# A change to a kernel

A Trainium2 kernel in raw Bass for eight cores. Each change is traced through the code before it is run; then its result is given, and at the end why.

## The inputs

From the reference program:

~~~python
kernel_name = 'mk_seq_postln_d1_jaxref_1024_f4214c'
def setup_inputs(seed: int = 0):
    np.random.seed(seed)
    _w = jnp.asarray
    def _L0_attn_setup():
        import jax, jax.numpy as jnp
        import numpy as np
        INV_SQRT2 = 0.7071067811865476
        def _haar_wavedec(x, level):
            details = []
            a = x
            for _ in range(level):
                e, o = (a[:, :, 0::2, :], a[:, :, 1::2, :])
                details.append((e - o) * INV_SQRT2)
                a = (e + o) * INV_SQRT2
            return [a] + details[::-1]
        def _haar_idwt_step(a, d):
            e = (a + d) * INV_SQRT2
            o = (a - d) * INV_SQRT2
            B, H, Lh, Dh = a.shape
            return jnp.stack([e, o], axis=3).reshape(B, H, 2 * Lh, Dh)
        key = jax.random.key(seed)
        ks = jax.random.split(key, 6)
        B, L, D, H, M = (8, 4096, 1024, 16, 3)
        Dh = D // H
        return {'query': jax.random.normal(ks[0], (B, L, D), jnp.float32), 'W_qkv': jax.random.normal(ks[1], (3 * D, D), jnp.float32) * 0.02, 'b_qkv': jnp.zeros((3 * D,), jnp.float32), 'W_out': jax.random.normal(ks[2], (D, D), jnp.float32) * 0.02, 'b_out': jnp.zeros((D,), jnp.float32), 'weight_q': jax.random.normal(ks[3], (H, M, Dh), jnp.float32), 'weight_v': jax.random.normal(ks[4], (H, M, Dh), jnp.float32)}
    _L0_attn_in = _L0_attn_setup()
    def _L0_ffn_setup():
        import jax, jax.numpy as jnp
        import numpy as np
        DIM = 1024
        HIDDEN = 3072
        SCALE = 1.0 / 127.0
        def _dequant(w_int, dtype):
            return w_int.astype(dtype) * jnp.asarray(SCALE, dtype)
        key = jax.random.key(seed)
        k_x, k_g, k_u, k_d = jax.random.split(key, 4)
        x = jax.random.normal(k_x, (4, 2048, DIM), dtype=jnp.float32)
        w_gate = jax.random.randint(k_g, (HIDDEN, DIM), -127, 128, dtype=jnp.int32)
        w_up = jax.random.randint(k_u, (HIDDEN, DIM), -127, 128, dtype=jnp.int32)
        w_down = jax.random.randint(k_d, (DIM, HIDDEN), -127, 128, dtype=jnp.int32)
        return {'x': x, 'w_gate': w_gate, 'w_up': w_up, 'w_down': w_down}
    _L0_ffn_in = _L0_ffn_setup()
    _d = {
        "L0_attn_query": _L0_attn_in["query"],
        "L0_attn_W_qkv": _L0_attn_in["W_qkv"],
        "L0_attn_b_qkv": _L0_attn_in["b_qkv"],
        "L0_attn_W_out": _L0_attn_in["W_out"],
        "L0_attn_b_out": _L0_attn_in["b_out"],
        "L0_attn_weight_q": _L0_attn_in["weight_q"],
        "L0_attn_weight_v": _L0_attn_in["weight_v"],
        "L0_ffn_w_gate": _L0_ffn_in["w_gate"],
        "L0_ffn_w_up": _L0_ffn_in["w_up"],
        "L0_ffn_w_down": _L0_ffn_in["w_down"],
    }
    _x0 = _d["L0_attn_query"]
    _d["L0_attn_query"] = jax.random.normal(jax.random.fold_in(jax.random.key(seed), 1), (2, 8192, 1024), dtype=_x0.dtype)
    del _x0
    return _d
~~~

## The kernel

This version passes the check below.

~~~python
import numpy as np
import concourse.bass as bass
import concourse.mybir as mybir
from concourse.bass_utils import run_bass_kernel_spmd
F32 = mybir.dt.float32
BF16 = mybir.dt.bfloat16
I32 = mybir.dt.int32
I8 = mybir.dt.int8
U8 = mybir.dt.uint8
AF = mybir.ActivationFunctionType
ALU = mybir.AluOpType
NCORES = 8
D = 1024
TOK = 2048
NCH = 8
NG = 4
TG = 512
HCN = 24
NQ = 12
S_DEQ = 1.0 / 127.0
S_DEQ2 = S_DEQ * S_DEQ
EPS = 1e-5
NT = 16
NY = 3
NINV = 6
NB = 32
C_L1 = 2.0 ** -1.5
C_L2 = 2.0 ** -3.0
C_L3 = 2.0 ** -4.5
BLOCKS = ([(0, 0), (1, 0), (0, 1), (1, 1)] + [(c, u) for c in range(2, NCH) for u in (0, 1)]
          + [(c, u) for c in range(NCH) for u in (2, 3)])
def _tiles(ap_):
    return ap_.rearrange("p (t i) -> p t i", i=128)
def _wout_bank(t, n):
    return (4 if t <= 6 else (4, 0, 2)[t % 3]) + n
def _down_bank(t, n):
    return (4, 2, 0)[(t % 8) % 3] + n
GU_ORDER = ("M5g", "N2g", "M5u", "N2u", "M1g", "M3g", "Q4g", "M1u", "M7g", "N6g", "M3u", "Q4u", "M7u", "N6u")
GU_A = {"g": 6, "u": 2}
GU_B = {"g": 7, "u": 3}
GU_C = {"g": 4, "u": 0}
GU_D = {"g": 5, "u": 1}
HO = tuple(range(0, 11)) + tuple(range(12, 23)) + (11, 23)
def _gu_done(j, name):
    return 14 * j + GU_ORDER.index(name) + 1
def _build_nc():
    nc = bass.Bass("TRN2", target_bir_lowering=False)
    xn_d = nc.dram_tensor("xn", [TOK, D], F32, kind="ExternalInput").ap()
    wq_d = nc.dram_tensor("wq", [NCH, 128, 8 * 128], F32, kind="ExternalInput").ap()
    wv_d = nc.dram_tensor("wv", [NCH, 128, 8 * 128], F32, kind="ExternalInput").ap()
    wo_d = nc.dram_tensor("wo", [NCH, 128, D], F32, kind="ExternalInput").ap()
    wgu_d = nc.dram_tensor("wgu", [NQ, 128, 8 * 512], I8, kind="ExternalInput").ap()
    wd_d = nc.dram_tensor("wd", [128, HCN * D], I8, kind="ExternalInput").ap()
    wfeat_d = nc.dram_tensor("wfeat", [128, NCH * 6], F32, kind="ExternalInput").ap()
    biasp_d = nc.dram_tensor("biasp", [128, NCH * 2], F32, kind="ExternalInput").ap()
    bout_d = nc.dram_tensor("bout", [1, D], F32, kind="ExternalInput").ap()
    y_d = nc.dram_tensor("y", [TOK, D], F32, kind="ExternalOutput").ap()
    AB = 212800
    _resv = nc.alloc_sbuf_tensor("resv", [128, AB], U8)
    BASE = nc.lookup_mloc(_resv).addr
    def at32(name, off, n):
        return nc.alloc_sbuf_tensor_at(name, [128, n], F32, offset=BASE + off).ap()
    def at16(name, off, n):
        return nc.alloc_sbuf_tensor_at(name, [128, n], BF16, offset=BASE + off).ap()
    cons = at32("t_cons", 0, 16)
    bias = at32("t_bias", 64, 16)
    bias3 = bias.rearrange("p (c k) -> p c k", k=2)
    wfeat = at32("t_wfeat", 128, 48)
    wf3 = wfeat.rearrange("p (c k) -> p c k", k=6)
    al3 = at32("t_alpha", 320, 24).rearrange("p (c k) -> p c k", k=3)
    ident = at16("t_ident", 448, 128)
    bst = at32("t_bst", 704, 2 * 12)
    mv = at32("t_mv", 832, 2 * 2)
    rs = at32("t_rs", 864, 2)
    bq8 = at32("t_bq", 896, NCH)
    bv8 = at32("t_bv", 928, NCH)
    o_h = 1024
    h = at16("t_h", o_h, HCN * 1024)
    xr = at32("t_xr", o_h, NT * D)
    wd = at16("t_wd", o_h + 49152, HCN * D)
    mix = at16("t_mix", o_h + 65536, NCH * TOK)
    o_x1T = o_h + 98304
    x1T = at16("t_x1T", o_x1T, NCH * 1024).rearrange("p (k t) -> p k t", t=1024)
    xbf = at16("t_xbf", o_x1T, 4 * D)
    o_x1n = o_x1T + 16384
    x1n = at16("t_x1n", o_x1n, NT * D)
    xh = at16("t_xh", o_x1n, 2 * NCH * 1024).rearrange("p (s k t) -> p s k t", k=NCH, t=1024)
    o_w = o_x1n + 32768
    wslot = [at16("t_w0", o_w, 7168), at16("t_w1", o_w + 14336, 7168)]
    slab = at16("t_slab", o_w, 16 * 1024)
    o_t = o_w + 28672
    tx = [at16(f"t_tx{i}", o_t + 4096 * i, 2048).rearrange("p (k t) -> p k t", t=TG) for i in range(3)]
    qb = at16("t_q", o_t + 4096, 4 * TG)
    pr = at16("t_p", o_t + 8192, 2 * 1024)
    o_s = o_t + 12288
    sg = [at32(f"t_sg{i}", o_s + 2048 * i, TG) for i in range(4)]
    a2 = at16("t_a2", o_s, 256).rearrange("p (t i) -> p t i", i=32)
    a1 = at16("t_a1", o_s + 512, 512).rearrange("p (t i) -> p t i", i=64)
    wo = at16("t_wo", o_s + 4096, NCH * D)
    yb = at32("t_yb", o_s + 8192, NY * D)
    haar = at16("t_haar", o_s + 20480, 128)
    assert o_s + 20480 + 256 <= AB
    def xblk(kb, gi):
        return x1T[:, 4 * kb:4 * kb + 4, TG * gi:TG * (gi + 1)]
    x_form = {"M5": xblk(1, 1), "N2": xblk(0, 0), "M1": tx[0], "M3": tx[1], "Q4": tx[2],
              "M7": xblk(1, 0), "N6": xblk(0, 1)}
    w_at = {"M5": 0, "M3": 1, "Q4": 2, "N6": 3, "M7": 4, "N2": 5, "M1": 6}
    def part(j, i):
        o = D * ((1, 2, 0), (0, 1, 2))[j // NQ][i // 2] + TG * (i % 2)
        return yb[:, o:o + TG]
    def w_form(j, m, u):
        o = 1024 * w_at[m] + 512 * u
        return wslot[j % 2][:, o:o + 512]
    pb = [nc.alloc_psum_tensor(f"pb{i}", [128, 512], F32).ap() for i in range(8)]
    S = nc.alloc_semaphore
    s_memset = S("memset")
    s_hdiag = S("haar_diagonals")
    s_haar = S("haar_matrix")
    s_warm = S("act_table_warm")
    s_ident = S("ident")
    s_alpha = S("alpha")
    s_wfeat = S("wfeat_load")
    s_bias = S("bias_load")
    s_x = [S(f"xload{t}") for t in range(NT)]
    s_cast = S("x_cast")
    s_hm = S("haar_mm")
    s_hev = S("haar_evicted")
    s_slab = [S(f"slab{i}") for i in range(16)]
    s_proj = S("proj")
    s_q = S("q_evicted")
    s_pv = S("qv_product")
    s_mix = S("mix_step")
    s_wo = [S(f"woload{i}") for i in range(NCH)]
    s_xb = [S(f"xresbias{t}") for t in range(NT)]
    s_wout = S("wout")
    s_y1 = S("y1")
    s_bn = S("bn_part")
    s_ag = S("bn_aggr")
    s_rs = S("rstd")
    s_x1 = S("x1n")
    s_tr = S("x1_transposed")
    s_x1T = S("x1T")
    s_xt = S("x_sum_dve")
    s_xp = S("x_sum_pool")
    s_wgu = [S(f"wgu{i}") for i in range(2)]
    s_wf = S("w_sum")
    s_gu = S("gate_up")
    s_p5 = S("m5_copy")
    s_cp = S("corner_copy")
    s_w = S("w_pre")
    s_z = S("z_copy")
    s_fin = S("gate_up_final")
    s_silu = S("silu")
    s_h = S("hidden")
    s_wd = S("wdload")
    s_dn = S("down")
    s_y2 = S("y2")
    s_yn = S("y_norm")
    s_yst = [S(f"ystore{i}") for i in range(NY)]
    def ybt(t):
        return yb[:, D * (t % NY):D * (t % NY + 1)]
    def xrt(t):
        return xr[:, D * t:D * (t + 1)]
    def xbft(t):
        return xbf[:, D * (t % 4):D * (t % 4 + 1)]
    def slabt(c, si):
        return slab[:, 1024 * (2 * c + si):1024 * (2 * c + si + 1)]
    def q_buf(b):
        return _tiles(qb[:, TG * (b % 4):TG * (b % 4 + 1)])
    def p_buf(c):
        return _tiles(pr[:, 1024 * (c % 2):1024 * (c % 2 + 1)])
    def sync_prog(e):
        def x_load(t):
            e.dma_start(out=xrt(t), in_=xn_d[128 * t:128 * (t + 1), :]).then_inc(s_x[t], 16)
        for t in range(4):
            x_load(t)
        e.dma_start(out=wfeat, in_=wfeat_d).then_inc(s_wfeat, 16)
        e.dma_start(out=bias, in_=biasp_d).then_inc(s_bias, 16)
        for t in range(4, 8):
            x_load(t)
        for c in range(2, 6):
            e.wait_ge(s_slab[2 * c + 1], 16)
            x_load(2 * c + 4)
            x_load(2 * c + 5)
        for t in range(NT):
            if t < NT - 1:
                e.wait_ge(s_yn, t + 1)
                e.dma_start(out=y_d[128 * t:128 * (t + 1), :], in_=ybt(NT + t)).then_inc(s_yst[(NT + t) % NY], 16)
            else:
                for n in range(2):
                    e.wait_ge(s_yn, t + 1 + n)
                    e.dma_start(out=y_d[128 * t:128 * (t + 1), TG * n:TG * (n + 1)],
                                in_=ybt(NT + t)[:, TG * n:TG * (n + 1)]).then_inc(s_yst[(NT + t) % NY], 16)
        for i in range(NY):
            n_st = len([t for t in range(NT) if (NT + t) % NY == i]) + (1 if (2 * NT - 1) % NY == i else 0)
            e.wait_ge(s_yst[i], 16 * n_st)
    def pool_prog(e):
        e.memset(cons[:, 0:1], EPS).then_inc(s_memset, 1)
        def slab_load(c):
            e.dma_start(out=slabt(c, 0), in_=wq_d[c]).then_inc(s_slab[2 * c], 16)
            e.dma_start(out=slabt(c, 1), in_=wv_d[c]).then_inc(s_slab[2 * c + 1], 16)
        def wo_load(kk):
            e.dma_start(out=wo[:, D * kk:D * (kk + 1)], in_=wo_d[kk]).then_inc(s_wo[kk], 16)
        def bias_add(t):
            e.wait_ge(s_x[t], 16)
            e.wait_ge(s_cast, t + 1)
            e.dma_start(out=xrt(t), in_=bout_d.to_broadcast([128, D]),
                        accum_op=ALU.add).then_inc(s_xb[t], 16)
        def wgu_load(j):
            w = wslot[j % 2]
            if j < 2:
                e.wait_ge(s_proj, (48, 60)[j])
            else:
                e.wait_ge(s_gu, _gu_done(j - 2, "Q4u"))
            e.dma_start(out=w[:, 0:3072], in_=wgu_d[j % NQ][:, 0:3072]).then_inc(s_wgu[j % 2], 16)
            if j >= 2:
                e.wait_ge(s_gu, _gu_done(j - 2, "N6u"))
            e.dma_start(out=w[:, 3072:4096], in_=wgu_d[j % NQ][:, 3072:4096]).then_inc(s_wgu[j % 2], 16)
        def x_sums(hh):
            e.wait_ge(s_x1T, 8 * (hh + 1))
            if hh == 0:
                e.wait_ge(s_mix, NINV * 16)
            else:
                e.wait_ge(s_gu, _gu_done(NQ - 1, "N6u"))
            e.tensor_tensor(out=tx[2], in0=xblk(1, 0), in1=xblk(0, 0), op=ALU.subtract).then_inc(s_xp, 1)
            e.wait_ge(s_xp, 3 * hh + 1)
            e.tensor_tensor(out=xblk(1, 0), in0=xblk(1, 0), in1=xblk(1, 1), op=ALU.add).then_inc(s_xp, 1)
            e.wait_ge(s_xt, 2 * hh + 2)
            e.tensor_tensor(out=xblk(0, 1), in0=xblk(0, 0), in1=xblk(0, 1), op=ALU.add).then_inc(s_xp, 1)
        e.dma_start(out=slabt(0, 0), in_=wq_d[0]).then_inc(s_slab[0], 16)
        e.memset(haar[:, 64:128], 0.0).then_inc(s_hdiag, 1)
        for k in range(2):
            e.wait_ge(s_hdiag, 1 + k)
            e.affine_select(out=haar[:, 64:128], in_=haar[:, 64:128], pattern=[[-1, 64]], compare_op=ALU.not_equal,
                            fill=1.0 - 2.0 * k, base=-64 * k, channel_multiplier=1).then_inc(s_hdiag, 1)
        e.wait_ge(s_x[1], 16)
        e.dma_start(out=slabt(0, 1), in_=wv_d[0]).then_inc(s_slab[1], 16)
        e.wait_ge(s_x[3], 16)
        slab_load(1)
        e.wait_ge(s_x[6], 16)
        for c in range(2, NCH):
            slab_load(c)
        e.memset(ident, 1.0).then_inc(s_ident, 1)
        e.wait_ge(s_ident, 1)
        e.affine_select(out=ident, in_=ident, pattern=[[-1, 128]], compare_op=ALU.is_equal, fill=0.0,
                        base=0, channel_multiplier=1).then_inc(s_ident, 1)
        for kk in range(NCH):
            wo_load(kk)
        for t in range(10):
            bias_add(t)
        wgu_load(0)
        for t in range(10, NT):
            bias_add(t)
        wgu_load(1)
        x_sums(0)
        for j in range(2, 2 * NQ):
            if j == NQ + 2:
                x_sums(1)
            wgu_load(j)
            if j < 6:
                q = j - 2
                e.wait_ge(s_wout, 2 * NT)
                e.wait_ge(s_x1, NT)
                e.dma_start(out=wd[:, 6 * D * q:6 * D * (q + 1)],
                            in_=wd_d[:, 6 * D * q:6 * D * (q + 1)]).then_inc(s_wd, 16)
    def tensor_prog(e):
        def haar_mm(t):
            e.wait_ge(s_cast, t + 1)
            for i in range(2):
                k = 2 * t + i
                if k >= 4:
                    e.wait_ge(s_hev, k - 3)
                for kk in range(4):
                    f = 128 * (4 * i + kk)
                    mm = e.matmul(pb[4 + k % 4][:, 128 * kk:128 * (kk + 1)], xbft(t)[:, f:f + 128], haar,
                                  start=True, stop=True, skip_group_check=True)
                mm.then_inc(s_hm, 1)
        def proj(b):
            c, u = BLOCKS[b]
            e.wait_ge(s_hev, 8 * (u + 1))
            for si in range(2):
                e.wait_ge(s_slab[2 * c + si], 16)
                if b >= 2:
                    if si == 0:
                        e.wait_ge(s_q, 4 * (b - 1))
                    else:
                        e.wait_ge(s_pv, 2 * (b - 1))
                for kk in range(8):
                    mm = e.matmul(pb[2 * (b % 2) + si], slabt(c, si)[:, 128 * kk:128 * (kk + 1)],
                                  xh[:, u // 2, kk, TG * (u % 2):TG * (u % 2 + 1)],
                                  start=(kk == 0), stop=(kk == 7))
                mm.then_inc(s_proj, 1)
        def wout_mm(t, n, ks):
            for kk in ks:
                mm = e.matmul(pb[_wout_bank(t, n)], mix[:, kk * TOK + 128 * t:kk * TOK + 128 * (t + 1)],
                              wo[:, D * kk + TG * n:D * kk + TG * (n + 1)],
                              start=(kk == 0), stop=(kk == 7), skip_group_check=True)
            return mm
        def wout(t):
            if t == 0:
                e.wait_ge(s_mix, NINV * 8)
                for kk in range(NCH):
                    e.wait_ge(s_wo[kk], 16)
            for n in range(2):
                if t == 0:
                    e.wait_ge(s_hev, 2 * NT)
                elif t <= 6:
                    e.wait_ge(s_y1, 2 * (t - 1) + n + 1)
                elif t <= 8:
                    e.wait_ge(s_q, 4 * (t + 24))
                    e.wait_ge(s_pv, 2 * (t + 24))
                else:
                    e.wait_ge(s_y1, 2 * (t - 3) + n + 1)
                if t == 8:
                    e.wait_ge(s_mix, NINV * 15)
                    wout_mm(t, n, range(7))
                else:
                    wout_mm(t, n, range(8)).then_inc(s_wout, 1)
            if t == 8:
                e.wait_ge(s_mix, NINV * 16)
                for n in range(2):
                    wout_mm(t, n, (7,)).then_inc(s_wout, 1)
        def transposes(t):
            e.wait_ge(s_x1, t + 1)
            if t >= 2:
                e.wait_ge(s_x1T, t - 1)
            else:
                e.wait_ge(s_hev, 2 * NT)
                e.wait_ge(s_ident, 2)
            if t in (8, 9):
                e.wait_ge(s_fin, 4 * NQ - 2)
                e.wait_ge(s_silu, 4 * NQ)
            o = pb[6 + t % 2].bitcast(BF16)
            for kk in range(8):
                mm = e.transpose(o[:, 128 * kk:128 * (kk + 1)], x1n[:, D * t + 128 * kk:D * t + 128 * (kk + 1)],
                                 ident)
            mm.then_inc(s_tr, 1)
        e.wait_ge(s_haar, 5)
        for t in range(4):
            haar_mm(t)
        proj(0)
        haar_mm(4)
        haar_mm(5)
        proj(1)
        haar_mm(6)
        haar_mm(7)
        for b in range(2, 16):
            proj(b)
            if b in (5, 7, 9, 11):
                haar_mm(b + 3)
                haar_mm(b + 4)
        for c in range(NCH):
            proj(16 + 2 * c)
            proj(17 + 2 * c)
            wout(c)
            if c >= 2:
                transposes(c - 2)
        for t in range(8, NT):
            wout(t)
            if t < 10:
                transposes(t - 2)
        def product(j, name):
            m, u = name[0:2], name[2]
            if m == "M5":
                bank, opens = GU_A[u], True
            elif m == "N2":
                bank, opens = GU_B[u], True
            elif m == "M3":
                bank, opens = GU_A[u], False
            elif m == "Q4":
                bank, opens = GU_B[u], False
            elif m == "N6":
                bank, opens = GU_D[u], False
            else:
                bank, opens = GU_C[u], False
            w = w_form(j, m, 0 if u == "g" else 1)
            x = x_form[m]
            for kk in range(4):
                mm = e.matmul(pb[bank], w[:, 128 * kk:128 * (kk + 1)], x[:, kk, :],
                              start=(opens and kk == 0), stop=(kk == 3), skip_group_check=True)
            mm.then_inc(s_gu, 1)
        def quad(j):
            hh, q = j // NQ, j % NQ
            if q == 0:
                e.wait_ge(s_x1T, 8 * (hh + 1))
                if hh == 1:
                    e.wait_ge(s_y2, 15)
            else:
                e.wait_ge(s_silu, 4 * j)
            e.wait_ge(s_wf, 3 * j + 2)
            product(j, "M5g")
            product(j, "N2g")
            if q == 0:
                if hh == 0:
                    e.wait_ge(s_y1, 30)
                else:
                    e.wait_ge(s_y2, 15)
            else:
                e.wait_ge(s_cp, 4 * j)
            product(j, "M5u")
            if q == 0 and hh == 1:
                e.wait_ge(s_y2, 16)
            product(j, "N2u")
            e.wait_ge(s_w, 2 * j + 1)
            e.wait_ge(s_wf, 3 * j + 3)
            if q == 0:
                e.wait_ge(s_xt, 2 * hh + 2)
            product(j, "M1g")
            product(j, "M3g")
            if q == 0:
                e.wait_ge(s_xp, 3 * hh + 1)
            product(j, "Q4g")
            e.wait_ge(s_w, 2 * j + 2)
            product(j, "M1u")
            if q == 0:
                e.wait_ge(s_xp, 3 * hh + 2)
            e.wait_ge(s_z, 2 * j + 1)
            product(j, "M7g")
            if q == 0:
                e.wait_ge(s_xp, 3 * hh + 3)
            product(j, "N6g")
            product(j, "M3u")
            product(j, "Q4u")
            e.wait_ge(s_z, 2 * j + 2)
            product(j, "M7u")
            product(j, "N6u")
        for hh in range(2):
            for q in range(NQ):
                quad(NQ * hh + q)
            if hh == 0:
                e.wait_ge(s_wd, 64)
            for tt in range(8):
                t = 8 * hh + tt
                for n in range(2):
                    if tt >= 3:
                        e.wait_ge(s_y2, 2 * (t - 3) + n + 1)
                    elif tt == 0 and n == 0:
                        e.wait_ge(s_silu, 4 * NQ * (hh + 1))
                    for i, hc in enumerate(HO):
                        if tt == 0 and n == 0:
                            if i == 0:
                                e.wait_ge(s_h, 4 * NQ * (hh + 1) - 4)
                            if i == HCN - 2:
                                e.wait_ge(s_h, 4 * NQ * (hh + 1))
                        mm = e.matmul(pb[_down_bank(t, n)],
                                      h[:, hc * 1024 + 128 * tt:hc * 1024 + 128 * (tt + 1)],
                                      wd[:, D * hc + TG * n:D * hc + TG * (n + 1)],
                                      start=(i == 0), stop=(i == HCN - 1))
                    mm.then_inc(s_dn, 1)
                if hh == 0 and tt < 4:
                    transposes(8 + 2 * tt)
                    transposes(9 + 2 * tt)
    def scalar_prog(e):
        e.wait_ge(s_memset, 1)
        e.activation(out=cons[:, 1:2], in_=cons[:, 0:1], func=AF.Copy, bias=0.0, scale=1.0).then_inc(s_warm, 1)
        def haar_evict(t):
            for i in range(2):
                k = 2 * t + i
                e.wait_ge(s_hm, k + 1)
                e.activation(out=xh[:, t // 8, 4 * i:4 * i + 4, 128 * (t % 8):128 * (t % 8 + 1)],
                             in_=_tiles(pb[4 + k % 4]), func=AF.Copy, bias=0.0, scale=1.0).then_inc(s_hev, 1)
        def q_evict(b):
            c = BLOCKS[b][0]
            e.wait_ge(s_proj, 2 * b + 1)
            if b >= 4:
                e.wait_ge(s_pv, 2 * (b - 3))
            src = _tiles(pb[2 * (b % 2)])
            dst = q_buf(b)
            e.activation(out=dst[:, :, 0:16], in_=src[:, :, 0:16], func=AF.Identity,
                         bias=bq8[:, c:c + 1], scale=al3[:, c, 0:1]).then_inc(s_q, 1)
            e.activation(out=dst[:, :, 16:32], in_=src[:, :, 16:32], func=AF.Copy,
                         bias=0.0, scale=al3[:, c, 1:2]).then_inc(s_q, 1)
            e.activation(out=dst[:, :, 32:64], in_=src[:, :, 32:64], func=AF.Copy,
                         bias=0.0, scale=al3[:, c, 2:3]).then_inc(s_q, 1)
            e.activation(out=dst[:, :, 64:128], in_=src[:, :, 64:128], func=AF.Copy,
                         bias=0.0, scale=C_L1).then_inc(s_q, 1)
        def rstd(L):
            e.wait_ge(s_ag, L + 1)
            e.activation(out=rs[:, L % 2:L % 2 + 1], in_=mv[:, 2 * (L % 2) + 1:2 * (L % 2) + 2], func=AF.Ln,
                         bias=cons[:, 0:1], scale=1.0).then_inc(s_rs, 1)
            e.wait_ge(s_rs, 2 * L + 1)
            e.activation(out=rs[:, L % 2:L % 2 + 1], in_=rs[:, L % 2:L % 2 + 1], func=AF.Exp,
                         bias=0.0, scale=-0.5).then_inc(s_rs, 1)
        def x1T_evict(t):
            e.wait_ge(s_tr, t + 1)
            e.activation(out=x1T[:, :, 128 * (t % 8):128 * (t % 8 + 1)],
                         in_=pb[6 + t % 2].bitcast(BF16).rearrange("p (k t) -> p k t", t=128),
                         func=AF.Copy, bias=0.0, scale=1.0).then_inc(s_x1T, 1)
        for t in range(4):
            haar_evict(t)
        e.wait_ge(s_alpha, 5)
        q_evict(0)
        haar_evict(4)
        haar_evict(5)
        q_evict(1)
        haar_evict(6)
        haar_evict(7)
        for b in range(2, 16):
            q_evict(b)
            if b in (5, 7, 9, 11):
                haar_evict(b + 3)
                haar_evict(b + 4)
        e.wait_ge(s_memset, 1)
        for c in range(NCH):
            q_evict(16 + 2 * c)
            q_evict(17 + 2 * c)
            rstd(c)
            if c >= 2:
                x1T_evict(c - 2)
        for t in range(8, NT):
            if t < 10:
                x1T_evict(t - 2)
            rstd(t)
        def m5_copy(j, i):
            e.wait_ge(s_gu, _gu_done(j, "M5" + "gu"[i]))
            if j == 0:
                e.wait_ge(s_wout, 2 * NT)
            elif j == NQ:
                e.wait_ge(s_yst[0], 32)
            else:
                e.wait_ge(s_w, 2 * j - 1 + i)
            e.activation(out=part(j, i), in_=pb[GU_A["gu"[i]]], func=AF.Copy, bias=0.0, scale=1.0).then_inc(s_p5, 1)
        def corner_copy(j, i):
            u = "gu"[i // 2]
            e.wait_ge(s_gu, _gu_done(j, ("M3", "Q4")[i % 2] + u))
            if j == 0:
                e.wait_ge(s_wout, 2 * NT)
            elif j == NQ:
                e.wait_ge(s_yst[1 + i // 2], 48)
            else:
                e.wait_ge(s_fin, 4 * j - 3 + (1, 0, 3, 2)[i])
                if i >= 2:
                    e.wait_ge(s_h, 4 * j - 5 + i)
            e.activation(out=part(j, 2 + i), in_=pb[(GU_A, GU_B)[i % 2][u]], func=AF.Copy,
                         bias=0.0, scale=1.0).then_inc(s_cp, 1)
        def z_copy(j, i):
            u = "gu"[i]
            e.wait_ge(s_gu, _gu_done(j, "M1" + u))
            if i == 1 and j > 0:
                e.wait_ge(s_h, 4 * j)
            if j == 0:
                e.wait_ge(s_y1, 32 - 4 * i)
            elif j == NQ:
                e.wait_ge(s_y2, 16)
            e.activation(out=pb[GU_D[u]], in_=pb[GU_C[u]], func=AF.Copy, bias=0.0, scale=-1.0).then_inc(s_z, 1)
        def silu(j, i, bank):
            if j > 0:
                e.wait_ge(s_h, 4 * (j - 1) + i + 1)
            e.activation(out=sg[i], in_=pb[bank], func=AF.Silu, bias=0.0, scale=S_DEQ).then_inc(s_silu, 1)
        for hh in range(2):
            for q in range(NQ):
                j = NQ * hh + q
                m5_copy(j, 0)
                m5_copy(j, 1)
                z_copy(j, 0)
                corner_copy(j, 0)
                silu(j, 0, GU_A["g"])
                corner_copy(j, 1)
                z_copy(j, 1)
                silu(j, 1, GU_B["g"])
                e.wait_ge(s_fin, 4 * j + 1)
                silu(j, 2, GU_C["g"])
                corner_copy(j, 2)
                e.wait_ge(s_fin, 4 * j + 2)
                silu(j, 3, GU_D["g"])
                corner_copy(j, 3)
            for tt in range(8):
                if hh == 0 and tt < 4:
                    x1T_evict(8 + 2 * tt)
                    x1T_evict(9 + 2 * tt)
                rstd(NT + 8 * hh + tt)
    def vector_prog(e):
        def cast(t):
            e.wait_ge(s_x[t], 16)
            if t >= 4:
                e.wait_ge(s_hm, 2 * (t - 3))
            e.tensor_copy(xbft(t), xrt(t)).then_inc(s_cast, 1)
        def alphas():
            e.wait_ge(s_wfeat, 16)
            for j, cst in ((0, C_L3), (1, C_L3), (2, C_L2)):
                e.scalar_tensor_tensor(out=al3[:, :, j], in0=wf3[:, :, j], scalar=cst,
                                       in1=wf3[:, :, 3 + j], op0=ALU.mult, op1=ALU.mult).then_inc(s_alpha, 1)
            e.wait_ge(s_bias, 16)
            e.tensor_scalar(out=bv8, in0=bias3[:, :, 1], scalar1=8.0, scalar2=None,
                            op0=ALU.mult).then_inc(s_alpha, 1)
            e.wait_ge(s_alpha, 4)
            e.scalar_tensor_tensor(out=bq8, in0=bias3[:, :, 0], scalar=8.0, in1=al3[:, :, 0],
                                   op0=ALU.mult, op1=ALU.mult).then_inc(s_alpha, 1)
        def qv_product(b):
            c, u = BLOCKS[b]
            e.wait_ge(s_q, 4 * (b + 1))
            e.wait_ge(s_proj, 2 * b + 2)
            if 8 * (u // 2) + c >= 2:
                e.wait_ge(s_mix, NINV * (8 * (u // 2) + c - 1))
            dst = p_buf(c)[:, 4 * (u % 2):4 * (u % 2) + 4, :]
            vsrc = _tiles(pb[2 * (b % 2) + 1])
            qsrc = q_buf(b)
            e.scalar_tensor_tensor(out=dst[:, :, 0:16], in0=vsrc[:, :, 0:16], scalar=bv8[:, c:c + 1],
                                   in1=qsrc[:, :, 0:16], op0=ALU.add, op1=ALU.mult).then_inc(s_pv, 1)
            e.tensor_tensor(out=dst[:, :, 16:128], in0=vsrc[:, :, 16:128], in1=qsrc[:, :, 16:128],
                            op=ALU.mult).then_inc(s_pv, 1)
        def inverse(c, half):
            p = p_buf(c)
            n = NINV * (8 * half + c)
            e.wait_ge(s_pv, 2 * (BLOCKS.index((c, 2 * half + 1)) + 1))
            e.tensor_tensor(out=a2[:, :, 0:16], in0=p[:, :, 0:16], in1=p[:, :, 16:32],
                            op=ALU.add).then_inc(s_mix, 1)
            e.tensor_tensor(out=a2[:, :, 16:32], in0=p[:, :, 0:16], in1=p[:, :, 16:32],
                            op=ALU.subtract).then_inc(s_mix, 1)
            e.wait_ge(s_mix, n + 2)
            e.tensor_tensor(out=a1[:, :, 0:32], in0=a2, in1=p[:, :, 32:64], op=ALU.add).then_inc(s_mix, 1)
            e.tensor_tensor(out=a1[:, :, 32:64], in0=a2, in1=p[:, :, 32:64], op=ALU.subtract).then_inc(s_mix, 1)
            m = _tiles(mix[:, c * TOK + 1024 * half:c * TOK + 1024 * (half + 1)])
            e.wait_ge(s_mix, n + 4)
            e.tensor_tensor(out=m[:, :, 0:64], in0=a1, in1=p[:, :, 64:128], op=ALU.add).then_inc(s_mix, 1)
            e.tensor_tensor(out=m[:, :, 64:128], in0=a1, in1=p[:, :, 64:128], op=ALU.subtract).then_inc(s_mix, 1)
        def yt(L):
            return xrt(L) if L < NT else ybt(L)
        def stats(L, done):
            st = bst[:, 12 * (L % 2):12 * (L % 2 + 1)]
            for n in range(2):
                e.wait_ge(done, 2 * (L % NT) + n + 1)
                e.bn_stats(out=st[:, 6 * n:6 * (n + 1)], in_=yt(L)[:, TG * n:TG * (n + 1)]).then_inc(s_bn, 1)
            e.wait_ge(s_bn, 2 * L + 2)
            e.bn_aggr(out=mv[:, 2 * (L % 2):2 * (L % 2 + 1)], in_=st).then_inc(s_ag, 1)
        def normalise(L, dst, lo, hi, done):
            if lo == 0:
                e.wait_ge(s_rs, 2 * L + 2)
            e.tensor_scalar(out=dst, in0=yt(L)[:, lo:hi], scalar1=mv[:, 2 * (L % 2):2 * (L % 2) + 1],
                            scalar2=rs[:, L % 2:L % 2 + 1], op0=ALU.subtract, op1=ALU.mult).then_inc(done, 1)
        def x1_norm(t):
            normalise(t, x1n[:, D * t:D * (t + 1)], 0, D, s_x1)
        def y_norm(t):
            normalise(NT + t, ybt(NT + t), 0, D, s_yn)
        def w_sum(j, i):
            w = wslot[j % 2].rearrange("p (s f) -> p s f", f=1024)
            if i == 0:
                e.wait_ge(s_wgu[j % 2], 32 * (j // 2 + 1))
                if j >= 2:
                    e.wait_ge(s_gu, _gu_done(j - 2, "N6u"))
                e.tensor_tensor(out=w[:, 4:6], in0=w[:, 0:4:3], in1=w[:, 2:3].to_broadcast([128, 2, 1024]),
                                op=ALU.add).then_inc(s_wf, 1)
            elif i == 1:
                e.wait_ge(s_wf, 3 * j + 1)
                e.tensor_tensor(out=w[:, 0:4:3], in0=w[:, 0:4:3], in1=w[:, 1:2].to_broadcast([128, 2, 1024]),
                                op=ALU.add).then_inc(s_wf, 1)
            else:
                e.tensor_tensor(out=w[:, 6], in0=w[:, 1], in1=w[:, 2], op=ALU.subtract).then_inc(s_wf, 1)
        def x_sum(hh, i):
            e.wait_ge(s_x1T, 8 * (hh + 1))
            if hh == 1:
                e.wait_ge(s_gu, _gu_done(NQ - 1, "N6u"))
            e.tensor_tensor(out=tx[i], in0=xblk(0, i), in1=xblk(1, 1),
                            op=ALU.subtract if i else ALU.add).then_inc(s_xt, 1)
        def w_pre(j, i):
            u = "gu"[i]
            e.wait_ge(s_gu, _gu_done(j, "N2" + u))
            e.wait_ge(s_p5, 2 * j + 1 + i)
            if i == 0 and j > 0:
                e.wait_ge(s_silu, 4 * j)
            elif i == 1 and j > 0:
                e.wait_ge(s_h, 4 * j - 1)
            e.tensor_tensor(out=pb[GU_C[u]], in0=pb[GU_B[u]], in1=part(j, i), op=ALU.subtract).then_inc(s_w, 1)
        def final(j, i):
            u = "gu"[i // 2]
            e.wait_ge(s_gu, _gu_done(j, ("M7", "N6")[i % 2] + u))
            e.wait_ge(s_cp, 4 * j + 2 * (i // 2) + 2)
            bank = pb[(GU_C, GU_D)[i % 2][u]]
            e.tensor_tensor(out=bank, in0=bank, in1=part(j, 2 + 2 * (i // 2) + 1 - i % 2),
                            op=ALU.subtract).then_inc(s_fin, 1)
        def h_mult(j, i):
            hc = j % NQ + (0, NQ, 0, NQ)[i]
            gi = (1, 0, 0, 1)[i]
            e.wait_ge(s_silu, 4 * j + i + 1)
            if i < 2:
                e.wait_ge(s_cp, 4 * j + 3 + i)
                up = part(j, 4 + i)
            else:
                e.wait_ge(s_fin, 4 * j + i + 1)
                up = pb[(GU_C, GU_D)[i - 2]["u"]]
            e.tensor_tensor(out=h[:, hc * 1024 + gi * TG:hc * 1024 + (gi + 1) * TG],
                            in0=up, in1=sg[i], op=ALU.mult).then_inc(s_h, 1)
        def y1_add(t):
            e.wait_ge(s_xb[t], 16)
            for n in range(2):
                e.wait_ge(s_wout, 2 * t + n + 1)
                e.tensor_tensor(out=xrt(t)[:, TG * n:TG * (n + 1)], in0=pb[_wout_bank(t, n)],
                                in1=xrt(t)[:, TG * n:TG * (n + 1)], op=ALU.add).then_inc(s_y1, 1)
        def haar_matrix():
            sq = a1[:, 0:2, :]
            e.wait_ge(s_hdiag, 3)
            e.tensor_tensor(out=sq[:, 0], in0=haar[:, 64:128], in1=haar[:, 64:128], op=ALU.mult).then_inc(s_haar, 1)
            e.wait_ge(s_haar, 1)
            e.tensor_tensor(out=haar[:, 32:64], in0=sq[:, 0, 0:32], in1=sq[:, 0, 32:64],
                            op=ALU.subtract).then_inc(s_haar, 1)
            e.wait_ge(s_haar, 2)
            e.tensor_tensor(out=sq[:, 1, 0:32], in0=haar[:, 32:64], in1=haar[:, 32:64], op=ALU.mult).then_inc(s_haar, 1)
            e.wait_ge(s_haar, 3)
            e.tensor_tensor(out=haar[:, 0:16], in0=sq[:, 1, 0:16], in1=sq[:, 1, 16:32], op=ALU.add).then_inc(s_haar, 1)
            e.tensor_tensor(out=haar[:, 16:32], in0=sq[:, 1, 0:16], in1=sq[:, 1, 16:32],
                            op=ALU.subtract).then_inc(s_haar, 1)
        haar_matrix()
        for t in range(4):
            cast(t)
        alphas()
        cast(4)
        cast(5)
        qv_product(0)
        cast(6)
        cast(7)
        qv_product(1)
        qv_product(2)
        inverse(0, 0)
        qv_product(3)
        inverse(1, 0)
        for c in range(2, NCH):
            for i in range(2):
                if c < 6:
                    cast(2 * c + 4 + i)
                qv_product(2 * c + i)
            inverse(c, 0)
        for c in range(NCH):
            qv_product(16 + 2 * c)
            if c > 0:
                x1_norm(c - 1)
            qv_product(17 + 2 * c)
            inverse(c, 1)
            y1_add(c)
            stats(c, s_y1)
            if 4 <= c < 7:
                w_sum(0, c - 4)
        for t in range(8, NT):
            y1_add(t)
            x1_norm(t - 1)
            stats(t, s_y1)
            if t in (13, 14):
                x_sum(0, t - 13)
        for hh in range(2):
            for q in range(NQ):
                j = NQ * hh + q
                w_pre(j, 0)
                if q > 0:
                    h_mult(j - 1, 3)
                elif hh == 0:
                    x1_norm(NT - 1)
                else:
                    y_norm(7)
                w_pre(j, 1)
                if q < NQ - 1:
                    for i in range(3):
                        w_sum(j + 1, i)
                final(j, 0)
                final(j, 1)
                if q == 0 and hh == 1:
                    e.wait_ge(s_dn, 16)
                h_mult(j, 0)
                h_mult(j, 1)
                final(j, 2)
                final(j, 3)
                h_mult(j, 2)
            h_mult(NQ * hh + NQ - 1, 3)
            for tt in range(8):
                t = 8 * hh + tt
                if t >= NY:
                    e.wait_ge(s_yst[(NT + t) % NY], 16 * (t // NY))
                for n in range(2):
                    e.wait_ge(s_dn, 2 * t + n + 1)
                    e.scalar_tensor_tensor(out=ybt(NT + t)[:, TG * n:TG * (n + 1)], in0=pb[_down_bank(t, n)],
                                           scalar=S_DEQ2, in1=x1n[:, D * t + TG * n:D * t + TG * (n + 1)],
                                           op0=ALU.mult, op1=ALU.add).then_inc(s_y2, 1)
                stats(NT + t, s_y2)
                if t == 7:
                    continue
                if t < NT - 1:
                    y_norm(t)
                else:
                    normalise(NT + t, ybt(NT + t)[:, 0:TG], 0, TG, s_yn)
                    normalise(NT + t, ybt(NT + t)[:, TG:D], TG, D, s_yn)
                if 1 <= t < 4:
                    w_sum(NQ, t - 1)
                if t in (4, 5):
                    x_sum(1, t - 4)
    with nc.Block() as block:
        block.sync(sync_prog)
        block.scalar(scalar_prog)
        block.tensor(tensor_prog)
        block.vector(vector_prog)
        block.gpsimd(pool_prog)
    return nc
def _pack_lhsT(w_t, n_out_chunks):
    d_in, d_out = w_t.shape
    k = d_in // 128
    a = w_t.reshape(k, 128, n_out_chunks, 128)
    return np.ascontiguousarray(a.transpose(2, 1, 0, 3)).reshape(n_out_chunks, 128, k * 128)
def _host_pack(inputs):
    w_qkv = np.asarray(inputs["L0_attn_W_qkv"], dtype=np.float32)
    b_qkv = np.asarray(inputs["L0_attn_b_qkv"], dtype=np.float32)
    w_out = np.asarray(inputs["L0_attn_W_out"], dtype=np.float32)
    b_out = np.asarray(inputs["L0_attn_b_out"], dtype=np.float32)
    wq_w = np.asarray(inputs["L0_attn_weight_q"], dtype=np.float32)
    wv_w = np.asarray(inputs["L0_attn_weight_v"], dtype=np.float32)
    w_gate = np.asarray(inputs["L0_ffn_w_gate"])
    w_up = np.asarray(inputs["L0_ffn_w_up"])
    w_down = np.asarray(inputs["L0_ffn_w_down"])
    wq = _pack_lhsT(np.ascontiguousarray(w_qkv[0:1024].T), NCH)
    wv = _pack_lhsT(np.ascontiguousarray(w_qkv[2048:3072].T), NCH)
    wo = np.ascontiguousarray(w_out.T).reshape(NCH, 128, D)
    def _to_i8(a):
        assert a.dtype == np.int32 and a.dtype.byteorder in ("=", "<")
        return np.ascontiguousarray(a.view(np.int8)[..., 0::4])
    wg_p = _pack_lhsT(np.ascontiguousarray(w_gate.T), HCN)
    wu_p = _pack_lhsT(np.ascontiguousarray(w_up.T), HCN)
    gu = np.stack([wg_p, wu_p], axis=1).reshape(2, NQ, 2, 128, 2, 512)
    wgu = _to_i8(np.ascontiguousarray(np.stack(
        [gu[i, :, g, :, k] for i, k in ((0, 1), (0, 0), (1, 1), (1, 0)) for g in range(2)],
        axis=2)).reshape(NQ, 128, 8 * 512))
    wd = _to_i8(np.ascontiguousarray(
        w_down.T.reshape(HCN, 128, D).transpose(1, 0, 2)).reshape(128, HCN * D))
    def _per_partition(a):
        return np.ascontiguousarray(a.reshape(NCH, 128, -1).transpose(1, 0, 2)).reshape(128, -1)
    wfeat = _per_partition(np.concatenate(
        [wq_w.transpose(0, 2, 1).reshape(D, 3), wv_w.transpose(0, 2, 1).reshape(D, 3)], axis=1))
    biasp = _per_partition(np.stack([b_qkv[0:1024], b_qkv[2048:3072]], axis=1))
    bout = np.ascontiguousarray(b_out.reshape(1, D))
    return {"wq": wq, "wv": wv, "wo": wo, "wgu": wgu, "wd": wd,
            "wfeat": wfeat, "biasp": biasp, "bout": bout}
def kernel(**inputs):
    x = np.asarray(inputs["L0_attn_query"], dtype=np.float32)
    common = _host_pack(inputs)
    _BREV = [0, 4, 2, 6, 1, 5, 3, 7]
    xt = x.reshape(16384 // 128, 16, 8, D)[:, :, _BREV, :].transpose(0, 2, 1, 3).reshape(16384, D)
    nc = _build_nc()
    in_maps = [dict(common, xn=np.ascontiguousarray(xt[i * TOK:(i + 1) * TOK])) for i in range(NCORES)]
    res = run_bass_kernel_spmd(nc, in_maps, core_ids=list(range(NCORES)))
    out = np.concatenate([np.asarray(res.results[i]["y"]) for i in range(NCORES)], axis=0)
    out = out.reshape(16384 // 128, 8, 16, D).transpose(0, 2, 1, 3)[:, :, _BREV, :]
    return np.ascontiguousarray(out.reshape(2, 8192, D).astype(np.float32))
~~~

## The check

Each version is built for the chip and then run in the instruction-level simulator with its race detector on. The run must end, and the outputs must be finite and agree with the reference within bounds. A version can fail by a data race, a semaphore race, a deadlock, NaN or inf, wrong values, a read of memory that it has not written, or a refusal by the build. The simulator fills memory that was never written with NaN and refuses most reads of bytes that still belong to an earlier tile.

## Change 1, to the kernel above

~~~diff
--- before.py
+++ after.py
@@ -137,11 +137,12 @@
     s_bn = S("bn_part")
     s_ag = S("bn_aggr")
     s_rs = S("rstd")
+    s_silu0 = S("silu_table")
+    s_half = S("half_const")
     s_x1 = S("x1n")
     s_tr = S("x1_transposed")
     s_x1T = S("x1T")
-    s_xt = S("x_sum_dve")
-    s_xp = S("x_sum_pool")
+    s_xt = S("x_sum")
     s_wgu = [S(f"wgu{i}") for i in range(2)]
     s_wf = S("w_sum")
     s_gu = S("gate_up")
@@ -196,6 +197,7 @@
             e.wait_ge(s_yst[i], 16 * n_st)
     def pool_prog(e):
         e.memset(cons[:, 0:1], EPS).then_inc(s_memset, 1)
+        e.memset(cons[:, 2:3], -0.5).then_inc(s_half, 1)
         def slab_load(c):
             e.dma_start(out=slabt(c, 0), in_=wq_d[c]).then_inc(s_slab[2 * c], 16)
             e.dma_start(out=slabt(c, 1), in_=wv_d[c]).then_inc(s_slab[2 * c + 1], 16)
@@ -216,17 +218,13 @@
             if j >= 2:
                 e.wait_ge(s_gu, _gu_done(j - 2, "N6u"))
             e.dma_start(out=w[:, 3072:4096], in_=wgu_d[j % NQ][:, 3072:4096]).then_inc(s_wgu[j % 2], 16)
-        def x_sums(hh):
-            e.wait_ge(s_x1T, 8 * (hh + 1))
-            if hh == 0:
-                e.wait_ge(s_mix, NINV * 16)
-            else:
-                e.wait_ge(s_gu, _gu_done(NQ - 1, "N6u"))
-            e.tensor_tensor(out=tx[2], in0=xblk(1, 0), in1=xblk(0, 0), op=ALU.subtract).then_inc(s_xp, 1)
-            e.wait_ge(s_xp, 3 * hh + 1)
-            e.tensor_tensor(out=xblk(1, 0), in0=xblk(1, 0), in1=xblk(1, 1), op=ALU.add).then_inc(s_xp, 1)
-            e.wait_ge(s_xt, 2 * hh + 2)
-            e.tensor_tensor(out=xblk(0, 1), in0=xblk(0, 0), in1=xblk(0, 1), op=ALU.add).then_inc(s_xp, 1)
+        def rstd_pool(L):
+            e.wait_ge(s_ag, L + 1)
+            e.tensor_scalar(out=rs[:, L % 2:L % 2 + 1], in0=mv[:, 2 * (L % 2) + 1:2 * (L % 2) + 2], scalar1=EPS,
+                            scalar2=None, op0=ALU.add).then_inc(s_rs, 1)
+            e.wait_ge(s_rs, 2 * L + 1)
+            e.tensor_tensor(out=rs[:, L % 2:L % 2 + 1], in0=rs[:, L % 2:L % 2 + 1], in1=cons[:, 2:3],
+                            op=ALU.pow).then_inc(s_rs, 1)
         e.dma_start(out=slabt(0, 0), in_=wq_d[0]).then_inc(s_slab[0], 16)
         e.memset(haar[:, 64:128], 0.0).then_inc(s_hdiag, 1)
         for k in range(2):
@@ -252,17 +250,22 @@
         for t in range(10, NT):
             bias_add(t)
         wgu_load(1)
-        x_sums(0)
+        e.wait_ge(s_half, 1)
+        rstd_pool(11)
+        def wd_load(q):
+            e.wait_ge(s_wout, 2 * NT)
+            if q < 2:
+                e.wait_ge(s_x1, NT)
+            e.dma_start(out=wd[:, 6 * D * q:6 * D * (q + 1)],
+                        in_=wd_d[:, 6 * D * q:6 * D * (q + 1)]).then_inc(s_wd, 16)
         for j in range(2, 2 * NQ):
-            if j == NQ + 2:
-                x_sums(1)
             wgu_load(j)
-            if j < 6:
-                q = j - 2
-                e.wait_ge(s_wout, 2 * NT)
-                e.wait_ge(s_x1, NT)
-                e.dma_start(out=wd[:, 6 * D * q:6 * D * (q + 1)],
-                            in_=wd_d[:, 6 * D * q:6 * D * (q + 1)]).then_inc(s_wd, 16)
+            if j in (4, 6, 8, 10):
+                rstd_pool(10 + j // 2)
+            if j in (2, 3):
+                wd_load(j)
+            elif j in (11, 12):
+                wd_load(j - 11)
     def tensor_prog(e):
         def haar_mm(t):
             e.wait_ge(s_cast, t + 1)
@@ -404,20 +407,20 @@
             e.wait_ge(s_w, 2 * j + 1)
             e.wait_ge(s_wf, 3 * j + 3)
             if q == 0:
-                e.wait_ge(s_xt, 2 * hh + 2)
+                e.wait_ge(s_xt, 5 * hh + 2)
             product(j, "M1g")
             product(j, "M3g")
             if q == 0:
-                e.wait_ge(s_xp, 3 * hh + 1)
+                e.wait_ge(s_xt, 5 * hh + 3)
             product(j, "Q4g")
             e.wait_ge(s_w, 2 * j + 2)
             product(j, "M1u")
             if q == 0:
-                e.wait_ge(s_xp, 3 * hh + 2)
+                e.wait_ge(s_xt, 5 * hh + 4)
             e.wait_ge(s_z, 2 * j + 1)
             product(j, "M7g")
             if q == 0:
-                e.wait_ge(s_xp, 3 * hh + 3)
+                e.wait_ge(s_xt, 5 * hh + 5)
             product(j, "N6g")
             product(j, "M3u")
             product(j, "Q4u")
@@ -507,10 +510,11 @@
             rstd(c)
             if c >= 2:
                 x1T_evict(c - 2)
-        for t in range(8, NT):
+        for t in range(8, 11):
             if t < 10:
                 x1T_evict(t - 2)
             rstd(t)
+        e.activation(out=cons[:, 3:4], in_=cons[:, 0:1], func=AF.Silu, bias=0.0, scale=1.0).then_inc(s_silu0, 1)
         def m5_copy(j, i):
             e.wait_ge(s_gu, _gu_done(j, "M5" + "gu"[i]))
             if j == 0:
@@ -551,6 +555,8 @@
             for q in range(NQ):
                 j = NQ * hh + q
                 m5_copy(j, 0)
+                if j == NQ:
+                    rstd(NT + 7)
                 m5_copy(j, 1)
                 z_copy(j, 0)
                 corner_copy(j, 0)
@@ -568,7 +574,8 @@
                 if hh == 0 and tt < 4:
                     x1T_evict(8 + 2 * tt)
                     x1T_evict(9 + 2 * tt)
-                rstd(NT + 8 * hh + tt)
+                if NT + 8 * hh + tt != NT + 7:
+                    rstd(NT + 8 * hh + tt)
     def vector_prog(e):
         def cast(t):
             e.wait_ge(s_x[t], 16)
@@ -616,13 +623,17 @@
             e.tensor_tensor(out=m[:, :, 64:128], in0=a1, in1=p[:, :, 64:128], op=ALU.subtract).then_inc(s_mix, 1)
         def yt(L):
             return xrt(L) if L < NT else ybt(L)
+        def bn_half(L, n, done):
+            st = bst[:, 12 * (L % 2):12 * (L % 2 + 1)]
+            e.wait_ge(done, 2 * (L % NT) + n + 1)
+            e.bn_stats(out=st[:, 6 * n:6 * (n + 1)], in_=yt(L)[:, TG * n:TG * (n + 1)]).then_inc(s_bn, 1)
+        def bn_join(L):
+            e.wait_ge(s_bn, 2 * L + 2)
+            e.bn_aggr(out=mv[:, 2 * (L % 2):2 * (L % 2 + 1)], in_=bst[:, 12 * (L % 2):12 * (L % 2 + 1)]).then_inc(s_ag, 1)
         def stats(L, done):
-            st = bst[:, 12 * (L % 2):12 * (L % 2 + 1)]
             for n in range(2):
-                e.wait_ge(done, 2 * (L % NT) + n + 1)
-                e.bn_stats(out=st[:, 6 * n:6 * (n + 1)], in_=yt(L)[:, TG * n:TG * (n + 1)]).then_inc(s_bn, 1)
-            e.wait_ge(s_bn, 2 * L + 2)
-            e.bn_aggr(out=mv[:, 2 * (L % 2):2 * (L % 2 + 1)], in_=st).then_inc(s_ag, 1)
+                bn_half(L, n, done)
+            bn_join(L)
         def normalise(L, dst, lo, hi, done):
             if lo == 0:
                 e.wait_ge(s_rs, 2 * L + 2)
@@ -650,8 +661,12 @@
             e.wait_ge(s_x1T, 8 * (hh + 1))
             if hh == 1:
                 e.wait_ge(s_gu, _gu_done(NQ - 1, "N6u"))
-            e.tensor_tensor(out=tx[i], in0=xblk(0, i), in1=xblk(1, 1),
-                            op=ALU.subtract if i else ALU.add).then_inc(s_xt, 1)
+            if i >= 3:
+                e.wait_ge(s_xt, 5 * hh + i)
+            out, a, b = ((tx[0], xblk(0, 0), xblk(1, 1)), (tx[1], xblk(0, 1), xblk(1, 1)),
+                         (tx[2], xblk(1, 0), xblk(0, 0)), (xblk(1, 0), xblk(1, 0), xblk(1, 1)),
+                         (xblk(0, 1), xblk(0, 0), xblk(0, 1)))[i]
+            e.tensor_tensor(out=out, in0=a, in1=b, op=ALU.subtract if i in (1, 2) else ALU.add).then_inc(s_xt, 1)
         def w_pre(j, i):
             u = "gu"[i]
             e.wait_ge(s_gu, _gu_done(j, "N2" + u))
@@ -660,6 +675,8 @@
                 e.wait_ge(s_silu, 4 * j)
             elif i == 1 and j > 0:
                 e.wait_ge(s_h, 4 * j - 1)
+            if j == 0:
+                e.wait_ge(s_y1, 2 * NT)
             e.tensor_tensor(out=pb[GU_C[u]], in0=pb[GU_B[u]], in1=part(j, i), op=ALU.subtract).then_inc(s_w, 1)
         def final(j, i):
             u = "gu"[i // 2]
@@ -731,24 +748,36 @@
                 w_sum(0, c - 4)
         for t in range(8, NT):
             y1_add(t)
-            x1_norm(t - 1)
-            stats(t, s_y1)
-            if t in (13, 14):
-                x_sum(0, t - 13)
+            if t < 11:
+                x1_norm(t - 1)
+            if t < 10:
+                stats(t, s_y1)
+            elif t == 10:
+                x_sum(0, 0)
+            elif t < 13:
+                x_sum(0, 2 * t - 21)
+                x_sum(0, 2 * t - 20)
+            elif t == 13:
+                stats(10, s_y1)
+            elif t == 14:
+                x1_norm(10)
+                stats(11, s_y1)
         for hh in range(2):
             for q in range(NQ):
                 j = NQ * hh + q
                 w_pre(j, 0)
                 if q > 0:
                     h_mult(j - 1, 3)
-                elif hh == 0:
-                    x1_norm(NT - 1)
-                else:
+                w_pre(j, 1)
+                if j == NQ:
                     y_norm(7)
-                w_pre(j, 1)
                 if q < NQ - 1:
                     for i in range(3):
                         w_sum(j + 1, i)
+                if 1 <= j < 10 and j % 2:
+                    x1_norm(11 + j // 2)
+                elif 1 <= j < 10:
+                    stats(11 + j // 2, s_y1)
                 final(j, 0)
                 final(j, 1)
                 if q == 0 and hh == 1:
@@ -768,7 +797,8 @@
                     e.scalar_tensor_tensor(out=ybt(NT + t)[:, TG * n:TG * (n + 1)], in0=pb[_down_bank(t, n)],
                                            scalar=S_DEQ2, in1=x1n[:, D * t + TG * n:D * t + TG * (n + 1)],
                                            op0=ALU.mult, op1=ALU.add).then_inc(s_y2, 1)
-                stats(NT + t, s_y2)
+                    bn_half(NT + t, n, s_y2)
+                bn_join(NT + t)
                 if t == 7:
                     continue
                 if t < NT - 1:
@@ -778,8 +808,11 @@
                     normalise(NT + t, ybt(NT + t)[:, TG:D], TG, D, s_yn)
                 if 1 <= t < 4:
                     w_sum(NQ, t - 1)
-                if t in (4, 5):
-                    x_sum(1, t - 4)
+                if t == 4:
+                    x_sum(1, 0)
+                elif t in (5, 6):
+                    x_sum(1, 2 * t - 9)
+                    x_sum(1, 2 * t - 8)
     with nc.Block() as block:
         block.sync(sync_prog)
         block.scalar(scalar_prog)
~~~

### Trace

1. The hunks in order.
 - Semaphores: `s_silu0` and `s_half` are new, `s_xp` goes, `s_xt` now counts five sums per half.
 - Pool: memset of `cons[:, 2:3]`; `x_sums` replaced by `rstd_pool` for L = 11 to 15; `wd_load` order becomes q = 2, 3, 0, 1 at j = 2, 3, 11, 12.
 - PE: waits on `s_xp` become `s_xt` 5hh+3, 4, 5.
 - ACT: `rstd` stops at L = 10; a Silu warm-up writes `cons[:, 3:4]`; `rstd(NT + 7)` moves between the two `m5_copy` of j = 12.
 - DVE: `stats` split in halves; all five x sums; `w_pre` at j = 0 waits `s_y1` 32; norms 11 to 15 and stats 12 to 15 move into j = 1 to 9; `y_norm(7)` follows `w_pre(12, 1)`; x sums of hh = 1 at t = 4, 5, 6.

2. Constants. `cons` has 16 columns, so columns 2 and 3 fit. Column 2 is written on Pool under `s_half`, and Pool executes `e.wait_ge(s_half, 1)` before `rstd_pool(11)`. Column 3 is written by ACT from column 0, after ACT's `s_memset` wait, and never read. No overlap.

3. Operands of `rstd_pool`: `mv`, `rs` and `cons` are fp32 SBUF columns, legal for GpSimd, which only PSUM is barred to. The value is (var + EPS) to the power -0.5, the old exp(-0.5 ln(var + EPS)) with a positive base. The Trainium skill does not say whether GpSimd's elementwise add carries `pow`; nothing printed refuses it. The read of `rs` after its write has `wait_ge(s_rs, 2 * L + 1)` between.

4. Can two engines' increments meet one `s_rs` wait? ACT makes 22 for L = 0 to 10. Pool's L = 11 waits `s_ag` 12, from `stats(11)`, which DVE issues after `x1_norm(10)` has waited `s_rs` 22. So Pool starts at 22 and its own wait for 23 is met only by its own add. ACT's next, L = 16, waits `s_ag` 17, raised after `x1_norm(15)` waited `s_rs` 32. Values 22 and 32 separate the owners.

5. `rs` and `mv` reuse, slot L % 2. L = 12 writes `mv[0]` at j = 2; the last user is `x1_norm(10)` at t = 14, and `bn_join(12)` first waits `s_bn` 26, raised by `bn_stats` that DVE issues after that norm; Pool overwrites `rs[0]` only after `s_ag` 13. L = 13 at j = 4 follows norm 11 at j = 1; L = 15 at j = 8 follows norm 13 at j = 5. `bst[L % 2]` is safe too: norm L-2 waited on `s_rs`, hence on `bn_aggr(L-2)`.

6. DVE tail by hand. t = 10: add, norm 9, x sum 0. t = 11: sums 1, 2. t = 12: sums 3, 4. t = 13: stats 10. t = 14: norm 10, stats 11. t = 15: add only. j = 1: norm 11; j = 2: stats 12; j = 3: norm 12; ending with j = 8: stats 15; j = 9: norm 15. Every L from 0 to 15 appears once, in order, so the `s_ag` and `s_x1` counts hold.

7. Does the delay let something overwrite `xr`? `h` covers bytes 0 to 49152 of the area, which is `xr` tiles 0 to 11. At j = 0 it writes chunks 0 and 12, bytes 0 and 24576, tiles 0 and 6, already normalised. Tile 11 (45056 to 49152) holds chunks 22 and 23, first written for q = 10; norm 11 ran at j = 1, and `h_mult(10, 1)` waits `s_silu` 42, which ACT gives behind its wait for `s_h` 38, from `h_mult(9, 1)`, issued by DVE after that norm. Tile 10 holds chunks 20, 21, written from q = 8. Closed.

8. `wd` quarters are 12288 bytes from 49152. q = 0 covers tiles 12 to 14; q = 1 covers tile 15 and the first 8192 bytes of `mix`; q = 2, 3 lie at 73728 to 98304, `mix` alone. The latter need only `s_wout` 32, since PE's readings of `mix` are finished then. The former also wait `s_x1` 16, raised by norm 15 after its stats. PE waits `s_wd` 64, the full sum of four DMAs, so their order does not matter.

9. Deadlock through Pool? DVE at j = 3 runs `w_sum(4, i)`, then norm 12 waits `s_rs` 26. Pool gives it after `wgu_load(4)`, which waits `_gu_done(2, "N6u")`; quad 2 needs nothing from norm 12, and `w_sum(4)` needs that same load. L = 13 sits after load 6 for DVE j = 5, L = 15 after load 10 for j = 9: same pattern. `rstd_pool(12)` waits stats 12 at j = 2, after `w_sum(3)`, whose load 3 is already issued. `wd_load(0)` follows load 11, which waits quad 9; norm 15 at j = 9 does not wait for load 11. No cycle.

10. X sums. Formulas: 0 and 1 as before; 2 is xblk(1,0) - xblk(0,0); 3 overwrites xblk(1,0) after `wait_ge(s_xt, 5hh + 3)`; 4 overwrites xblk(0,1) after 5hh + 4. Sum 1 has read old xblk(0,1), sum 2 old xblk(1,0). These equal the removed Pool lines. PE waits 2 for M1, M3, 3 for Q4, 4 for M7, 5 for N6, matching `x_form`; in half 1 they are 7 to 10.

11. The removed Pool wait `s_mix` 96 guarded `pr`, which shares bytes with `tx[2]`. Is it missing on DVE? DVE's `y1_add(8)` waits `s_wout` 17, and PE issues that after `e.wait_ge(s_mix, NINV * 16)`. So all inverse reads are finished by t = 11. `tx[0]` over the slab tail: `qv_product(31)` waited `s_proj` 64. In half 1 the `_gu_done(NQ - 1, "N6u")` wait covers PE's readings, and `s_x1T` 16 comes from evictions in tt 0 to 3, which do not depend on DVE t = 4.

12. `s_x1T` 8 at t = 10: PE transposes tile 7 after `wout(9)`; ACT evicts it before `rstd(9)`. `rstd(10)` waits stats 10 at t = 13, and nothing DVE does up to there needs ACT past eviction 7. Then ACT goes on to quad 0.

13. PSUM at j = 0. `w_pre(0, 0)` writes bank 4; tile 15's `y1_add` reads banks 4, 5 and the new wait `s_y1` 32 finishes it. PE opens banks 6 and 7 behind `s_x1T` 8, and 2 and 3 behind `s_y1` 30, tile 14's banks. `z_copy(0, 0)` into bank 5 waits 32.

14. Seam at j = 12. ACT: `m5_copy(12, 0)`, `rstd(23)`, `m5_copy(12, 1)`. `rstd(23)` waits `s_ag` 24, made at tt = 7, before any `w_pre`. DVE's `w_pre(12, 1)` needs `s_p5` 26, so follows it, then `y_norm(7)` finds `s_rs` 48. Its slot is 23 % 3 = 2; the first later writer is `corner_copy(12, 2)`, behind `s_yst[2]` 48, which the tile 7 store completes. ACT's work before that needs `final(12, 0)` and `final(12, 1)`, reached after `y_norm(7)`. No cycle.

15. `bn_half` in the y loop waits its own half's `s_y2`, and `bn_join` waits `s_bn` 2L+2; counts are unchanged.

16. No fault emerges. The riskiest access is the late `xr` reading of tiles 11 to 15 beside `h` and `wd`, closed by `if q < 2: e.wait_ge(s_x1, NT)` and by norm 11 at j = 1. What remains is whether the build takes `pow` on GpSimd. The forecast is a pass.

Verdict before the run: it passes the check (chance of passing: 86 in 100).

### Result

The version passed the check. It also gave the right result on a Trainium2 chip.

## Why change 1 passed

A near version deadlocked:

~~~text
DeadlockException: Deadlock detected!
simulate(): machine quiescent with 5 timeline(s) still parked — deadlock:
  Core 0: PE waits for PL, PL waits for PE.
  Core 0: PE is stuck at I-3375 (EventSemaphore, just before kernel.py:445): wdload (Sem193) is 48 and must be >= 64. PL I-6926 (DMACopy, kernel.py:258) would add 16, but comes 6 instructions after I-6920, where PL is stuck.
  Core 0: PL is stuck at I-6920 (EventSemaphore, just before kernel.py:217): gate_up (Sem185) is 168 and must be >= 180. PE I-3863 (Matmult, kernel.py:379) would add 1, but comes 488 instructions after I-3375, where PE is stuck; 167 more instructions would add to it.
[cut]
~~~

From that version to this one:

~~~diff
--- before.py
+++ after.py
@@ -255,5 +255,6 @@
         def wd_load(q):
             e.wait_ge(s_wout, 2 * NT)
-            e.wait_ge(s_x1, NT)
+            if q < 2:
+                e.wait_ge(s_x1, NT)
             e.dma_start(out=wd[:, 6 * D * q:6 * D * (q + 1)],
                         in_=wd_d[:, 6 * D * q:6 * D * (q + 1)]).then_inc(s_wd, 16)
@@ -262,5 +263,7 @@
             if j in (4, 6, 8, 10):
                 rstd_pool(10 + j // 2)
-            if 11 <= j < 15:
+            if j in (2, 3):
+                wd_load(j)
+            elif j in (11, 12):
                 wd_load(j - 11)
     def tensor_prog(e):
~~~

The place that could most easily have broken is where Pool issues the four `wd` quarter loads. PE passes quads 0 to 11, reaching `s_gu` 168, then needs `e.wait_ge(s_wd, 64)` before it can reach quad 12.

On Pool, `wgu_load(14)` first waits `_gu_done(12, "Q4u")`, which is 14·12 + 12 = 180, a count that only quad 12 gives. The near version used `if 11 <= j < 15`, so its fourth quarter came after that wait. The message shows exactly this: `wdload` is 48 with 64 needed, `gate_up` is 168 with 180 needed, and the DMACopy that would add 16 stands six instructions behind Pool's stop.

Here `if j in (2, 3)` and `elif j in (11, 12)` issue the last quarter after `wgu_load(12)`, whose final wait is `_gu_done(10, "N6u")` = 154, which PE passes before its `s_wd` wait.

The guard `if q < 2` belongs to the same repair. With an unconditional `s_x1` wait, `wd_load(2)` at j = 2 would wait for 16 norms, while norm 12 needs `rstd_pool(12)`, issued later on Pool at j = 4 (not run). Quarters 2 and 3 cover only `mix` bytes, so `s_wout` 32 suffices. The deciding rule, that each queue meets its waits in program order, is shown by the message and the code.

The trace in hindsight. Step 9 came nearest: it tested Pool against DVE, correctly, up to `wd_load(0)`, but did not test the last quarter against PE's wait at the end of half 0.

Step 8 is false in "so their order does not matter". The total is 64 either way, but quarters 0 and 1 at j = 2 and 3 would wait `s_x1` 16 ahead of `rstd_pool(12)`, and the near version shows that a fourth quarter behind `wgu_load(14)` stops at 48.

Two smaller clauses are false but harmless. Step 12 says that nothing on DVE up to t = 13 needs ACT past eviction 7, yet `x1_norm(9)` at t = 10 waits `s_rs` 20, which `rstd(9)` gives after that eviction; `rstd(9)` needs only stats 9 from t = 9. Step 14 says that ACT needs `final(12, 1)` before `corner_copy(12, 2)`; the code waits there only for `s_fin` 4j + 1 = 49, which `final(12, 0)` gives, and waits for 50 after that copy.

The pass settles the doubt of steps 3 and 16: the build takes `pow` on GpSimd, and the chip run gave the right result.

To carry over. When loads are moved later on a queue that also carries waits for a consumer's progress, compare the highest count awaited before the last load with the count that the consumer reaches before it waits for all of them. Here those are 154 against 168, and 182 in the near version, where Pool already stops at 180.
